# A change to a kernel

A Trainium2 kernel in raw Bass. Each change is traced through the code before it is run; then its result is given, and at the end why.

## The inputs

From the reference program:

~~~python
kernel_name = 'mk_prb_d2_jaxref_r8_a6a3e3'
~~~

The reference program's inputs, by name, type and shape:

~~~text
L0_attn_u: float32 [4, 256, 512]
L0_attn_Lambda_ri: float32 [64, 2]
L0_attn_p_ri: float32 [64, 2]
L0_attn_q_ri: float32 [64, 2]
L0_attn_Vc_ri: float32 [64, 64, 2]
L0_attn_Ct_ri: float32 [1, 64, 2]
L0_attn_Bp: float32 [64, 1]
L0_attn_D: float32 [1]
L0_attn_log_step: float32 [1]
L0_ffn_W_gate: float32 [1376, 512]
L0_ffn_W_up: float32 [1376, 512]
L0_ffn_W_down: float32 [512, 1376]
L1_attn_wq: float32 [512, 6144]
L1_attn_wkv: float32 [512, 8256]
L1_attn_wo: float32 [4096, 512]
L1_ffn_W_base: float32 [512, 512]
L1_ffn_b_base: float32 [512]
L1_ffn_W_gate: float32 [8, 512]
L1_ffn_W_thr: float32 [512]
L1_ffn_b_thr: float32 [1]
L1_ffn_A_w: float32 [8, 16, 512]
L1_ffn_B_w: float32 [8, 512, 16]
~~~

## The kernel

This version passes the check below. Parts that the changes do not touch are left out, as marked.

~~~python
from contextlib import ExitStack
import concourse.bass as bass
from concourse import mybir
P = 128
F32 = mybir.dt.float32
F32R = mybir.dt.float32r
ALU = mybir.AluOpType
ACT = mybir.ActivationFunctionType
AX_X = mybir.AxisListType.X
BATCH, SEQ, DM = 4, 256, 512
TOK = BATCH * SEQ
NT = TOK // P
KD = DM // P
HALF = TOK // 2
TH = NT // 2
# ... lines 16 to 23 left out
NE, RANK = 8, 16
ER = NE * RANK
WC = DM + ER + NE + 2
CUT = 384
# ... lines 28 to 35 left out
         ("S", 4), ("T", 3), ("V", 6), ("V", 7), ("K", 1, 1), ("O", 3)]
for _p, _unit in enumerate([("Q", 2, 0), ("K", 2, 0), ("Q", 2, 1), ("K", 2, 1),
                            ("Q", 3, 0), ("K", 3, 0), ("Q", 3, 1), ("K", 3, 1)], 5):
    START += [("S", _p), ("T", _p - 1), _unit, ("O", _p - 1)]
GROUP = START + [
    ("S", 13), ("T", 12), ("Q", 4, 0), ("O", 12),
    ("S", 14), ("T", 13), ("K", 4, 0), ("O", 13),
    ("S", 15), ("T", 14), ("V", 8), ("O", 14), ("W", 0), ("T", 15), ("V", 9), ("O", 15)] + [("W", t) for t in range(NT)][1:]
LAST_GROUP = START + [
    ("S", 13), ("T", 12), ("A", 0), ("O", 12),
    ("S", 14), ("T", 13), ("A", 1), ("A", 2), ("O", 13),
    ("S", 15), ("T", 14), ("A", 3), ("O", 14), ("A", 4), ("T", 15), ("A", 5), ("O", 15), ("A", 6), ("A", 7)] + [
    ("B", t) for t in range(NT)]
def units(steps):
# ... lines 50 to 56 stand in the diff
          ("N", 14), ("N", 15)]
LAST_SPLITS = [s for s in SPLITS if s[0] != "v" and s not in (("q", 4), ("k", 4))]
NQK = 2 * GH
NVO = GH + KD
RING = 2
def matmul3(nc, out, w_hi, w_lo, x_hi, x_lo, first, last):
    nc.tensor.matmul(out, w_hi, x_hi, start=first, stop=False)
    nc.tensor.matmul(out, w_hi, x_lo, start=False, stop=False)
    return nc.tensor.matmul(out, w_lo, x_hi, start=False, stop=last)
def as_f32(ap):
    return ap.bitcast(F32)
def layer0(nc, sem, shared, ins, ffn_sb, expert_sb, small_sb):
    acc, xT_hi, xT_lo, ident, ident_dram, banks, y_done = shared
    (x, w_gu, w_down, lam, p_ri, q_ri, ct, vc, bp, d_skip, log_step, om_rows, om_cols, tables,
# ... lines 71 to 78 stand in the diff
    wc_stage = tab[:, 0:KD * WC].rearrange("p (k n) -> p k n", k=KD)
# ... lines 80 to 85 stand in the diff
    gw = s4[:, 4, 0:TH * NE].rearrange("p (t e) -> p t e", t=TH)
    x_loaded = [sem(f"x_loaded{t}") for t in range(NT)]
    ident_loaded = sem("ident_loaded")
    gu_loaded = [sem(f"gu_loaded{i}") for i in range(2)]
    wd_loaded = [sem(f"wd_loaded{i}") for i in range(2)]
    s4_loaded = sem("s4_loaded")
    tab_loaded = sem("tab_loaded")
    wc_loaded = sem("wc_loaded")
    bias_loaded = sem("bias_loaded")
    gu_hi_done = sem("gu_hi_done")
    gu_ready = sem("gu_ready")
    gu_used = sem("gu_used")
    wait_passed = sem("wait_passed")
    silu_done = sem("silu_done")
# ... lines 100 to 112 left out
    zeros_set = sem("zeros_set")
# ... lines 114 to 120 left out
    toep_ready = sem("toep_ready")
    x1_done = sem("x1_done")
    comb_hi_done = sem("comb_hi_done")
    comb_ready = sem("comb_ready")
    base_done = sem("base_done")
    hg_done = sem("hg_done")
    base_added = sem("base_added")
    bias_added = sem("bias_added")
    ge_in = sem("ge_in")
    ge_done = sem("ge_done")
    hw_done = sem("hw_done")
    hwT_done = sem("hwT_done")
    hwT_hi_done = sem("hwT_hi_done")
    hwT_lo_done = sem("hwT_lo_done")
# ... lines 135 to 140 stand in the diff
                for j in range(2):
                    n = half * NF + j
                    body(it * 2 + j, n % 2, it + n // 2)
        if end > NF // 2:
            n = half * NF + NF - 1
            body(NF - 1, n % 2, n // 2)
    def sync_program(sp):
        def load_x(t):
            sp.dma_start(acc[:, t, :], x[t * P:(t + 1) * P, :]).then_inc(x_loaded[t], 16)
        def load_gu(f, i, seen):
            sp.wait_ge(gu_ready, seen * 2 + i + 1)
            sp.dma_start(gu_stage[:, i], w_gu[f]).then_inc(gu_loaded[i], 16)
        for t in range(TH):
            load_x(t)
        sp.dma_start(ident[:, :], ident_dram).then_inc(ident_loaded, 16)
# ... lines 156 to 170 left out
        for half in range(2):
# ... lines 172 to 182 left out
        sp.wait_ge(comb_ready, KD + 1)
        sp.wait_ge(xT_done, 2 * NT)
    def gpsimd_program(pool):
        for half in range(2):
            def split_gu(f, i, seen):
                n = seen * 2 + i
                pool.wait_ge(gu_loaded[i], seen * 16 + 16)
                pool.wait_ge(gu_used, n + 1)
                pool.sem_inc(wait_passed, 1)
                nc.gpsimd.tensor_scalar(gu_hi[:, i], gu_stage[:, i], 1.0, 1.0, ALU.mult, ALU.mult).then_inc(gu_hi_done, 1)
                pool.wait_ge(gu_hi_done, n + 1)
                nc.gpsimd.tensor_tensor(gu_lo[:, i], gu_stage[:, i], as_f32(gu_hi[:, i]),
                                        ALU.subtract).then_inc(gu_ready, 1)
            if half:
                ffn_tiles(pool, half, split_gu, 0, 2)
                pool.wait_ge(wc_loaded, 32)
                for k in range(KD):
                    nc.gpsimd.tensor_scalar(wc_hi[:, k], wc_stage[:, k], 1.0, 1.0,
                                            ALU.mult, ALU.mult).then_inc(comb_hi_done, 1)
                    pool.wait_ge(comb_hi_done, k + 1)
                    nc.gpsimd.tensor_tensor(wc_lo[:, k], wc_stage[:, k], as_f32(wc_hi[:, k]),
                                            ALU.subtract).then_inc(comb_ready, 1)
# ... lines 205 to 207 left out
            for c in range(NF):
# ... lines 209 to 215 left out
                nc.gpsimd.tensor_tensor(wd_lo[:, i], wd_stage[:, i], as_f32(wd_hi[:, i]),
                                        ALU.subtract).then_inc(wd_ready, 1)
                if n == 9:
                    pool.wait_ge(toep_copied, 1)
                    nc.gpsimd.affine_select(out=s4[:, 5, 0:P], in_=s4[:, 5, 0:P], compare_op=ALU.is_ge, fill=0.0,
                                            base=0, pattern=[[1, P]], channel_multiplier=-1).then_inc(toep_masked, 1)
        nc.gpsimd.tensor_scalar(wb_hi[:, :], wb_stage, 1.0, 1.0, ALU.mult, ALU.mult).then_inc(comb_hi_done, 1)
        pool.wait_ge(comb_hi_done, KD + 1)
        nc.gpsimd.tensor_tensor(wb_lo[:, :], wb_stage, as_f32(wb_hi[:, :]), ALU.subtract).then_inc(comb_ready, 1)
        pool.wait_ge(bias_loaded, 32)
        for t in range(NT):
            pool.wait_ge(xn_done, NT + t + 1)
            nc.gpsimd.tensor_tensor(acc[:, t, :], acc[:, t, :], bias, ALU.add).then_inc(bias_added, 1)
    def scalar_program(act, ahead):
# ... lines 230 to 234 left out
        def xT_evac(n, bank):
            act.wait_ge(xT_done, n + 1)
            t = n % NT
            nc.scalar.activation(xT_hi[:, :, t * P:(t + 1) * P],
                                 banks[:, bank, :].rearrange("p (k n) -> p k n", k=KD),
                                 ACT.Copy).then_inc(xT_hi_done, 1)
        def ffn(half):
            def silu_tile(f, i, seen):
                n = seen * 2 + i
                act.wait_ge(gu_used, n + 3)
                nc.scalar.activation(work[:, i], banks[:, G + 2 * i], ACT.Silu).then_inc(silu_done, 1)
                act.wait_ge(h_done, n + 3)
                nc.scalar.activation(hT_hi[:, f], work[:, 2 + i], ACT.Copy).then_inc(h_hi_done, 1)
            ffn_tiles(act, half, silu_tile)
        def hg_copy(tiles):
            for n in tiles:
                half, t = n // TH, n % TH
# ... lines 252 to 270 stand in the diff
            xT_evac(t, D + t)
        ffn(0)
        sqrt_var(2)
        for t in range(TH, NT):
            xT_evac(t, G + t - TH)
        act.wait_ge(toep_ready, 1)
        nc.scalar.activation(toep_hi[:, P:], s4[:, 6, :], ACT.Copy).then_inc(toep_ready, 1)
        ffn(1)
        sqrt_var(3)
        for t in range(TH):
            xT_evac(NT + t, G + t)
        sqrt_var(4)
        hg_copy(range(0, 2))
        for t in range(TH, NT):
            xT_evac(NT + t, D + t - TH)
# ... lines 286 to 296 stand in the diff
            chained[0] += 1
            ins.then_inc(dve_chain, 1)
            dve.wait_ge(dve_chain, chained[0])
        nc.vector.memset(gt[:, 8, :], 1.0).then_inc(ones_set, 1)
        dve.sem_inc(h_done, 2)
        dve.sem_inc(gu_ready, 2)
        dve.sem_inc(gu_used, 2)
        nc.vector.memset(as_f32(toep_lo[:, 0:P]), 0.0).then_inc(zeros_set, 1)
        nc.vector.memset(as_f32(toep_hi[:, 0:P]), 0.0)
        def stats(t):
            return nc.vector.bn_stats(st[:, t % TH, :], acc[:, t, :])
        def variance(tiles):
            for t in tiles:
# ... lines 310 to 312 left out
            nc.vector.tensor_scalar(ln[:, 0, js], mv[:, js, 1], EPS, None, ALU.add).then_inc(var_done, 1)
        def inverse_deviation(n, tiles):
# ... lines 315 to 319 left out
            link(nc.vector.tensor_scalar(y, y, -0.5, 1.5, ALU.mult, ALU.add))
            link(nc.vector.tensor_tensor(inv, inv, y, ALU.mult))
        def normalise(tiles):
            for t in tiles:
                j = t % TH
                nc.vector.tensor_scalar(work[:, j], acc[:, t, :], mv[:, j, 0:1], ln[:, 2, j:j + 1],
                                        ALU.subtract, ALU.mult).then_inc(xn_done, 1)
        def norm(n, tiles):
            variance(tiles)
            inverse_deviation(n, tiles)
            normalise(tiles)
# ... lines 331 to 335 left out
        def xT_evac(n, bank):
            dve.wait_ge(xT_hi_done, n + 1)
            cols = slice((n % NT) * P, (n % NT + 1) * P)
            nc.vector.tensor_tensor(xT_lo[:, :, cols], banks[:, bank, :].rearrange("p (k n) -> p k n", k=KD),
                                    as_f32(xT_hi[:, :, cols]), ALU.subtract).then_inc(xT_lo_done, 1)
        def ffn(half, between):
            def h_tile(f, i, seen):
                n = seen * 2 + i
                dve.wait_ge(silu_done, n + 1)
                nc.vector.tensor_tensor(work[:, 2 + i], banks[:, G + 2 * i + 1], work[:, i],
                                        ALU.mult).then_inc(h_done, 1)
                dve.wait_ge(h_hi_done, n + 1)
                nc.vector.tensor_tensor(hT_lo[:, f], work[:, 2 + i], as_f32(hT_hi[:, f]),
                                        ALU.subtract).then_inc(h_lo_done, 1)
            cuts = [0, *sorted(between), NF // 2 + 1]
            for first, end in zip(cuts, cuts[1:]):
                if first in between:
                    between[first]()
                ffn_tiles(dve, half, h_tile, first, end)
        one_m, one_p, w_im, dr, di, sq = (s4[0:NS, i, :] for i in range(6))
        def step_size():
# ... lines 357 to 359 left out
            link(nc.vector.tensor_scalar(n, xx, 1.4426950408889634, 1.5 * 2 ** 23, ALU.mult, ALU.add))
            link(nc.vector.tensor_scalar(n, n, -1.5 * 2 ** 23, None, ALU.add))
            link(nc.vector.scalar_tensor_tensor(r, n, -0.693359375, xx, ALU.mult, ALU.add))
            link(nc.vector.scalar_tensor_tensor(r, n, 2.12194440e-4, r, ALU.mult, ALU.add))
            nc.vector.tensor_scalar(exi[:, :], n, 127.0, 2.0 ** 23, ALU.add, ALU.mult)
            link(nc.vector.tensor_scalar(poly, r, 1 / 5040, 1 / 720, ALU.mult, ALU.add))
            for coef in (1 / 120, 1 / 24, 1 / 6, 1 / 2, 1.0, 1.0):
                link(nc.vector.tensor_scalar(poly, poly, r, coef, ALU.mult, ALU.add))
            link(nc.vector.tensor_scalar(sm[:, 9:10], poly, as_f32(exi[:, :]), 2.0, ALU.mult, ALU.mult))
        def cauchy_d():
            link(nc.vector.tensor_scalar(sm[:, 11:12], sm[:, 0:1], -1.0, None, ALU.mult))
            nc.vector.tensor_scalar(bb[:, 4:5], sm[:, 1:2], -1.0, None, ALU.mult)
            link(nc.vector.tensor_tensor(sm[:, 10:11], sm[:, 11:12], sm[:, 9:10], ALU.subtract))
            link(nc.vector.tensor_scalar(dr, one_m, sm[:, 9:10], None, ALU.mult))
            link(nc.vector.scalar_tensor_tensor(dr, one_p, sm[:, 11:12], dr, ALU.mult, ALU.add))
            link(nc.vector.scalar_tensor_tensor(dr, w_im, sm[:, 1:2], dr, ALU.mult, ALU.add))
            link(nc.vector.tensor_scalar(di, w_im, sm[:, 10:11], None, ALU.mult))
            link(nc.vector.scalar_tensor_tensor(di, one_p, bb[:, 4:5], di, ALU.mult, ALU.add))
        def cauchy_inverse():
            link(nc.vector.tensor_tensor(sq, dr, dr, ALU.mult))
            link(nc.vector.tensor_tensor(one_m, di, di, ALU.mult))
            link(nc.vector.tensor_tensor(sq, sq, one_m, ALU.add))
# ... lines 382 to 384 left out
        def cauchy_numerators():
            for c in range(2):
                link(nc.vector.tensor_tensor(sq[:, 0:NS], vcs[:, c * NS:(c + 1) * NS], bps[:, :], ALU.mult))
                link(nc.vector.tensor_reduce(bb[:, 2 * c:2 * c + 1], sq[:, 0:NS], AX_X, ALU.add))
            nc.vector.tensor_copy(bb[:, 1:2], sm[:, 2:3])
            link(nc.vector.tensor_copy(bb[:, 3:4], sm[:, 3:4]))
            for n, a in enumerate((6, 4)):
                re, im = sm[:, a:a + 1], sm[:, a + 1:a + 2]
                link(nc.vector.tensor_scalar(bb[:, 5:7], bb[:, 0:2], re, None, ALU.mult))
                link(nc.vector.scalar_tensor_tensor(vv[:, 2 * n:2 * n + 2], bb[:, 2:4], im, bb[:, 5:7],
                                                    ALU.mult, ALU.add))
                link(nc.vector.tensor_scalar(bb[:, 5:7], bb[:, 0:2], im, None, ALU.mult))
                link(nc.vector.scalar_tensor_tensor(vv[:, 4 + 2 * n:6 + 2 * n], bb[:, 2:4], re, bb[:, 5:7],
                                                    ALU.mult, ALU.subtract))
# ... lines 399 to 401 left out
        def roots():
            dve.wait_ge(cauchy_done, 1)
            nc.vector.tensor_copy(A[:, :, :], banks[:, D, 0:KD * 8].rearrange("p (t c) -> p t c",
# ... lines 405 to 411 left out
            def cmul(o, u, v, t):
# ... lines 413 to 416 left out
                nc.vector.tensor_tensor(c(o), c(t), c(t + 1), ALU.subtract)
                link(nc.vector.tensor_tensor(c(o + 1), c(t + 2), c(t + 3), ALU.add))
                return c(o), c(o + 1)
            den = cmul(0, (wr, wi), a(3), 8)
            link(nc.vector.tensor_scalar(c(0), c(0), 1.0, None, ALU.add))
# ... lines 422 to 425 left out
            link(nc.vector.tensor_tensor(c(8), c(8), c(9), ALU.add))
# ... lines 427 to 430 left out
            nc.vector.tensor_tensor(c(8), a(0)[0], quo[0], ALU.subtract)
            link(nc.vector.tensor_tensor(c(9), a(0)[1], quo[1], ALU.subtract))
            link(nc.vector.tensor_scalar(cs[:, 8:10, :], cs[:, 8:10, :], 2.0 / DM, None, ALU.mult))
        def phases():
            dve.wait_ge(tab_loaded, 16)
            for t in range(KD):
                re, im = cs[:, 8, t:t + 1], cs[:, 9, t:t + 1]
                nc.vector.tensor_scalar(s4[:, 6, 0:P], cos_t[:, t, 0:P], re, None, ALU.mult)
                link(nc.vector.tensor_scalar(s4[:, 6, P:2 * P], cos_t[:, t, 0:P], im, None, ALU.mult))
                nc.vector.scalar_tensor_tensor(uv[:, 0, t], sin_t[:, t, 0:P], im, s4[:, 6, 0:P], ALU.mult, ALU.add)
                link(nc.vector.scalar_tensor_tensor(uv[:, 1, t], sin_t[:, t, 0:P], re, s4[:, 6, P:2 * P],
                                                    ALU.mult, ALU.subtract))
            dve.sem_inc(uv_done, 1)
        def toeplitz():
            dve.wait_ge(toep_done, 1)
            nc.vector.tensor_copy(s4[:, 5, :], banks[:, G + 1, :]).then_inc(toep_copied, 1)
            dve.wait_ge(toep_masked, 1)
            nc.vector.tensor_copy(s4[:, 6, P:], s4[:, 5, P:])
            nc.vector.scalar_tensor_tensor(s4[:, 6, 0:P], ident[:, :], dsk[:, 0:1], s4[:, 5, 0:P],
                                           ALU.mult, ALU.add).then_inc(toep_ready, 1)
            dve.wait_ge(toep_ready, 2)
            nc.vector.tensor_tensor(toep_lo[:, P:], s4[:, 6, :], as_f32(toep_hi[:, P:]),
                                    ALU.subtract).then_inc(toep_ready, 1)
        def residual(half):
            for t in range(half * TH, half * TH + TH + half):
                if t < half * TH + TH:
                    dve.wait_ge(y_done, t + 1)
                    nc.vector.tensor_tensor(acc[:, t, :], acc[:, t, :], banks[:, D + t % TH, :],
                                            ALU.add).then_inc(x1_done, 1)
                if half and t > TH:
                    dve.wait_ge(x1_done, t)
                    ins = stats(t - 1)
            if half:
                link(ins)
# ... lines 465 to 471 stand in the diff
            nc.vector.tensor_tensor(acc[:, t, CUT:DM], acc[:, t, CUT:DM], banks[:, bank + 1, 0:DM - CUT],
                                    ALU.add).then_inc(base_added, 1)
        def gates(half):
            dve.wait_ge(hg_done, half * TH + TH)
            logits = hg[:, :, ER:ER + NE]
            def wide(i):
                return gt[:, i, :].unsqueeze(2).broadcast_to([P, TH, NE])
            link(nc.vector.tensor_reduce(gt[:, 2, :], logits, AX_X, ALU.max))
            nc.vector.tensor_tensor(ge, logits, wide(2), ALU.subtract).then_inc(ge_in, 1)
            nc.vector.tensor_scalar(gt[:, 0, :], hg[:, :, ER + NE], dsk[:, 1:2], None, ALU.add).then_inc(ge_in, 1)
            dve.wait_ge(ge_done, 2 * half + 2)
            nc.vector.tensor_reduce(gt[:, 3, :], ge, AX_X, ALU.add)
            link(nc.vector.tensor_scalar(gt[:, 4, :], gt[:, 1, :], 1.0, None, ALU.add))
            nc.vector.reciprocal(gt[:, 5, :], gt[:, 3, :])
            link(nc.vector.reciprocal(gt[:, 6, :], gt[:, 4, :]))
            nc.vector.tensor_tensor(gw, ge, wide(5), ALU.mult)
            link(nc.vector.tensor_scalar(gt[:, 6, :], gt[:, 6, :], MAX_THRESHOLD, None, ALU.mult))
            link(nc.vector.tensor_tensor(gw, gw, wide(6), ALU.subtract))
            link(nc.vector.tensor_scalar(gw, gw, 0.0, None, ALU.max))
            link(nc.vector.tensor_reduce(gt[:, 7, :], gw, AX_X, ALU.add))
            link(nc.vector.tensor_scalar(gt[:, 8, :], gt[:, 7, :], 0.0, None, ALU.is_equal))
            link(nc.vector.tensor_tensor(gt[:, 7, :], gt[:, 7, :], gt[:, 8, :], ALU.add))
            link(nc.vector.reciprocal(gt[:, 9, :], gt[:, 7, :]))
# ... lines 495 to 519 stand in the diff
        load_stats(second)
        inverse_deviation(0, first)
# ... lines 522 to 531 stand in the diff
        load_stats(range(TH, NT))
        norm(2, range(TH, NT))
        for t in range(TH, NT):
            xT_evac(t, G + t - TH)
        toeplitz()
        residual(0)
        ffn(1, {})
        for t in range(TH):
            ins = stats(t)
        link(ins)
        norm(3, range(TH))
        for t in range(TH):
            xT_evac(NT + t, G + t)
        residual(1)
        norm(4, range(TH, NT))
        for n in range(2):
            linear_add(n)
        for t in range(TH, NT):
            xT_evac(NT + t, D + t - TH)
        for n in range(2, TH):
            linear_add(n)
# ... lines 553 to 562 stand in the diff
            pe.wait_ge(xn_done, n + 1)
            for k in range(KD):
                ins = nc.tensor.transpose(banks[:, bank, k * P:(k + 1) * P],
                                          work[:, n % TH, k * P:(k + 1) * P], ident[:, :])
            ins.then_inc(xT_done, 1)
        def gate_up(half):
            def tile(f, i, seen):
                n = seen * 2 + i
                pe.wait_ge(gu_ready, n + 3)
                pe.wait_ge(h_done, n + 1)
                for m in range(2):
                    for k in range(KD):
                        cols = slice(half * HALF, (half + 1) * HALF)
                        ins = matmul3(nc, banks[:, G + 2 * i + m], gu_hi[:, i, m, k], gu_lo[:, i, m, k],
                                      xT_hi[:, k, cols], xT_lo[:, k, cols], k == 0, k == KD - 1)
                ins.then_inc(gu_used, 1)
            return tile
        def down(half, chunks):
            for c in chunks:
# ... lines 582 to 584 left out
                for t in range(TH):
                    cols = slice(t * P, (t + 1) * P)
                    ins = matmul3(nc, banks[:, D + t], hT_hi[:, c, cols], hT_lo[:, c, cols],
                                  wd_hi[:, n % 2], wd_lo[:, n % 2], c == 0, False)
                ins.then_inc(wd_used, 1)
        def convolve(half):
            pe.wait_ge(toep_ready, 3)
            for t in range(half * TH, half * TH + TH):
                cols = slice(t * P, (t + 1) * P)
                for j in range(KD):
                    lo = min(j * P, DM - 2 * P)
                    src = slice(P + lo - j * P, P + DM - j * P)
                    ins = matmul3(nc, banks[:, D + t % TH, lo:DM], xT_hi[:, j, cols], xT_lo[:, j, cols],
                                  toep_hi[:, src], toep_lo[:, src], False, j == KD - 1)
# ... lines 599 to 647 stand in the diff
        for t in range(KD):
            out = banks[:, D, 8 * t:8 * t + 8]
            nc.tensor.matmul(out, s4[0:NS, 3, t * P:(t + 1) * P], vv[:, 0:8], start=True, stop=False)
            ins = nc.tensor.matmul(out, s4[0:NS, 4, t * P:(t + 1) * P], vv[:, 8:16], start=False, stop=True)
        ins.then_inc(cauchy_done, 1)
        ffn_tiles(pe, 0, gate_up(0), 5, 6)
        pe.wait_ge(cauchy_read, 1)
        down(0, range(0, 6))
        for t in range(TH, NT):
            transposes(t, G + t - TH)
        down(0, range(6, 8))
        pe.wait_ge(xT_lo_done, NT)
        pe.wait_ge(uv_done, 1)
        for i, table in enumerate((cos_t, sin_t)):
            for t in range(KD):
                ins = nc.tensor.matmul(banks[:, G + 1, :], uv[:, i, t], table[:, t, :],
                                       start=i + t == 0, stop=i * KD + t == 2 * KD - 1)
        ins.then_inc(toep_done, 1)
        down(0, range(8, NF))
        convolve(0)
        ffn_tiles(pe, 1, gate_up(1), 0, 6)
        pe.wait_ge(x1_done, TH)
        down(1, range(0, 6))
        for t in range(TH):
            transposes(NT + t, G + t)
        down(1, range(6, NF))
        convolve(1)
        for n in range(2):
            linear(n)
        pe.wait_ge(x1_done, NT)
        for t in range(TH, NT):
# ... lines 679 to 689 stand in the diff
    acc, xT_hi, xT_lo, ident, ident_dram, banks, y_done = shared
    w_qk, w_v, w_o, mask_dram, out = ins
    oT_hi, oT_lo, wo_hi, wo_lo = late_sb
    (qT_hi, qT_lo, kT_hi, kT_lo, v_hi, v_lo, q_full, k_full, v_full, p_full, wqk_stage, wvo_stage, wqk_hi, wqk_lo,
     wv_hi, wv_lo, prob, pT_hi, pT_lo, mask, top, total, inv) = attention_sb
    G, S, T, O = 0, 4, 6, 7
    mask_loaded = sem("mask_loaded")
    qk_loaded = [sem(f"qk_loaded{i}") for i in range(RING)]
    vo_loaded = [sem(f"vo_loaded{i}") for i in range(RING)]
    qk_ready = sem("qk_ready")
    vo_ready = sem("vo_ready")
    unit_free = sem("unit_free")
    oT_ready = sem("oT_ready")
    QK0, VO0, FREE0, OT0 = 2 * RING, RING, GBANKS, 1
# ... lines 704 to 730 left out
    def unit_bank(n):
        return banks[:, G + (n - 1) % GBANKS]
# ... lines 733 to 736 left out
    def unit_parts(step, bank):
        if step[0] == "V":
            b = step[1] // 2 % BATCH
            return (bank, v_hi[:, b], v_lo[:, b]), None
        two = slice(2 * step[2], 2 * step[2] + 2)
        tiles = bank.rearrange("p (b r n) -> p b r n", b=2, r=2)
        if step[0] == "Q":
            return (tiles[:, :, 1], qT_hi[:, two], qT_lo[:, two]), (tiles[:, :, 0], q_full[:, two])
        cols = slice(step[2] * HALF, (step[2] + 1) * HALF)
        return (bank, kT_hi[:, cols], kT_lo[:, cols]), (tiles[:, :, 0], k_full[:, two])
# ... lines 747 to 749 left out
    def sync_program(sp):
# ... lines 751 to 767 left out
        for t in range(NT):
            sp.wait_ge(unit_free, (NG - 1) * NU + unit(LAST_GROUP, ("B", t)) + FREE0)
            sp.dma_start(out[t * P:(t + 1) * P, :], acc[:, t, :]).then_inc(out_done, 16)
        sp.wait_ge(out_done, 16 * NT)
    def gpsimd_program(pool):
        def split(src, hi, lo, count, ready):
            nc.gpsimd.tensor_scalar(hi, src, 1.0, 1.0, ALU.mult, ALU.mult).then_inc(split_hi, 1)
            pool.wait_ge(split_hi, count)
            nc.gpsimd.tensor_tensor(lo, src, as_f32(hi), ALU.subtract).then_inc(ready, 1)
        pool.wait_ge(qk_loaded[0], 16)
        for m in range(2):
            split(wqk_stage[:, 0, m], wqk_hi[:, 0, m], wqk_lo[:, 0, m], m + 1, qk_ready)
        for k in range(KD):
            pool.wait_ge(vo_loaded[k % RING], 16 * (k // RING + 1))
            split(wvo_stage[:, k % RING], wv_hi[:, k], wv_lo[:, k], 2 + k + 1, vo_ready)
        def group(g, splits):
            pieces = 2 + KD
            for kind, n in splits:
# ... lines 786 to 805 left out
                split(src, hi, lo, g * (NQK + NVO) + pieces, ready)
        groups(pool, group, SPLITS, LAST_SPLITS)
    def unit_evac_hi(act, n, g, step):
        (src, hi, _), whole = unit_parts(step, unit_bank(n))
        act.wait_ge(unit_done, g * NU + n)
        if whole:
            nc.scalar.activation(whole[1], whole[0], ACT.Copy)
        nc.scalar.activation(hi, src, ACT.Copy).then_inc(unit_hi, 1)
    def unit_evac_lo(dve, n, split_n, g, step):
        (src, hi, lo), _ = unit_parts(step, unit_bank(n))
        dve.wait_ge(unit_hi, g * n_split_units + split_n)
        nc.vector.tensor_tensor(lo, src, as_f32(hi), ALU.subtract).then_inc(unit_free, 1)
# ... lines 818 to 836 left out
    def scalar_program(act):
        def exps(g, p):
            act.wait_ge(s_top, g * PAIRS + p + 1)
            for r, pr, _, _ in row_tiles(p):
# ... lines 841 to 843 left out
        def group(g, steps):
            for step in steps:
# ... lines 846 to 849 left out
                elif step[0] == "T":
                    p = step[1]
                    act.wait_ge(t_done, g * PAIRS + p + 1)
                    nc.scalar.activation(p_full[:, p % 2], banks[:, T, 2 * P:3 * P], ACT.Copy)
                    nc.scalar.activation(pT_hi[:, p % 2], banks[:, T, 0:2 * P], ACT.Copy).then_inc(pT_hi_done, 1)
                    if p + 1 < PAIRS:
                        exps(g, p + 1)
                elif step[0] == "O" and step[1] % 2:
                    h, half = step[1] // BATCH, step[1] % BATCH // 2
                    act.wait_ge(o_done, g * PAIRS + step[1] + 1)
                    nc.scalar.activation(oT_hi[:, h, half * HALF:(half + 1) * HALF], banks[:, O],
                                         ACT.Copy).then_inc(oT_hi_done, 1)
        groups(act, group, GROUP, LAST_GROUP)
    def vector_program(dve):
# ... lines 864 to 866 left out
        def group(g, steps):
            for step in steps:
                if step[0] == "S":
# ... lines 870 to 872 left out
                    for r, pr, sc, ma in row_tiles(p):
                        ins = nc.vector.tensor_tensor_reduce(out=pr, in0=sc, in1=ma, scale=-QK_SCALE, scalar=3e38,
                                                             op0=ALU.add, op1=ALU.min,
# ... lines 876 to 883 left out
                elif step[0] in "WAB":
                    t, n = step[1], unit(steps, step)
                    dve.wait_ge(unit_done, g * NU + n)
                    nc.vector.tensor_tensor(acc[:, t, :], acc[:, t, :], unit_bank(n), ALU.add).then_inc(unit_free, 1)
                elif step[0] == "T":
                    p = step[1]
                    dve.wait_ge(pT_hi_done, g * PAIRS + p + 1)
                    nc.vector.tensor_tensor(pT_lo[:, p % 2], banks[:, T, 0:2 * P],
                                            as_f32(pT_hi[:, p % 2]), ALU.subtract).then_inc(pT_ready, 1)
                    if p + 1 < PAIRS:
                        inverse(g, p + 1)
                elif step[0] == "O" and step[1] % 2:
                    h, half = step[1] // BATCH, step[1] % BATCH // 2
                    cols = slice(half * HALF, (half + 1) * HALF)
                    dve.wait_ge(oT_hi_done, g * (PAIRS // 2) + step[1] // 2 + 1)
                    nc.vector.tensor_tensor(oT_lo[:, h, cols], banks[:, O], as_f32(oT_hi[:, h, cols]),
                                            ALU.subtract).then_inc(oT_ready, 1)
        dve.wait_ge(mask_loaded, 16)
        groups(dve, group, GROUP, LAST_GROUP)
    def project(pe, n, g, step):
        kind, h, half = step
        m, cols = "QK".index(kind), slice(half * HALF, (half + 1) * HALF)
        pe.wait_ge(unit_free, g * NU + n - GBANKS + FREE0)
        pe.wait_ge(qk_ready, g * NQK + 2 * h + m + 1 + QK0)
        for k in range(KD):
            ins = matmul3(nc, unit_bank(n), wqk_hi[:, h % RING, m, k], wqk_lo[:, h % RING, m, k],
                          xT_hi[:, k, cols], xT_lo[:, k, cols], k == 0, k == KD - 1)
        ins.then_inc(unit_done, 1)
    def values_or_output(pe, u, g, step):
        kind, n = step
        cols = slice(n % NT * P, (n % NT + 1) * P)
        pe.wait_ge(unit_free, g * NU + u - GBANKS + FREE0)
        heads = range(GH)
        if kind == "V":
            if n in (0, 1, NT, NT + 1):
                pe.wait_ge(vo_ready, g * NVO + (vo_piece("v", KD - 1) + 1 if n >= NT else KD) + VO0)
            left, right = (xT_hi, xT_lo), (wv_hi, wv_lo)
# ... lines 921 to 925 left out
        for k in heads:
            ins = matmul3(nc, unit_bank(u), left[0][:, k, cols], left[1][:, k, cols],
                          right[0][:, k], right[1][:, k], k == heads.start, k == heads.stop - 1)
        ins.then_inc(unit_done, 1)
    def tensor_program(pe):
        def group(g, steps):
            for step in steps:
# ... lines 933 to 947 left out
                elif kind == "T":
                    pe.wait_ge(norm_done, g * PAIRS + n + 1)
                    for block in range(3):
                        part = slice(block * P, (block + 1) * P)
                        ins = nc.tensor.transpose(banks[:, T, part], prob[:, n % 2, part], ident[:, :])
                    ins.then_inc(t_done, 1)
                elif kind == "O":
# ... lines 955 to 960 left out
                    cols = slice(b % 2 * SEQ, (b % 2 + 1) * SEQ)
                    d = slice(h * DH, (h + 1) * DH)
                    matmul3(nc, banks[:, O, cols], v_hi[:, b, d], v_lo[:, b, d], pT_hi[:, n % 2], pT_lo[:, n % 2],
                            True, False)
                    ins = nc.tensor.matmul(banks[:, O, cols.start + P:cols.stop], v_full[:, b, d], p_full[:, n % 2],
# ... lines 966 to 977 left out
def build(nc, x, w_gu, w_down, lam, p_ri, q_ri, ct, vc, bp, d_skip, log_step, om_rows, om_cols, tables,
          w_comb, b_base, b_thr, w_expb, w_qk, w_v, w_o, identity, mask, out):
    with ExitStack() as ctx:
        def place(stack, *tensors):
            return [stack.enter_context(nc.sbuf_tensor(name, shape, dt)) for name, shape, dt in tensors]
        def split(name, shape):
            return (f"{name}_hi", shape, F32R), (f"{name}_lo", shape, F32R)
        def sem(name):
            return ctx.enter_context(nc.semaphore(name))
        acc, xT_hi, xT_lo, ident = place(ctx, ("acc", [P, NT, DM], F32), *split("xT", [P, KD, TOK]),
                                         ("ident", [P, P], F32))
        small_sb = place(ctx, ("vcs", [NS, 2 * NS], F32), ("bps", [NS, NS], F32), ("sm", [NS, 12], F32),
                         ("ex", [NS, 4], F32), ("exi", [NS, 1], mybir.dt.int32), ("bb", [NS, 8], F32),
                         ("vv", [NS, 16], F32), ("omc", [P, 2, KD], F32), ("cs", [P, 12, KD], F32),
                         ("A", [P, KD, 8], F32), ("dsk", [P, 2], F32), ("st", [P, TH, 6], F32),
                         ("mv", [P, TH, 2], F32), ("ln", [P, 4, TH], F32), ("gt", [P, 10, TH], F32))
# ... lines 994 to 1002 stand in the diff
                           ("work", [P, 4, DM], F32), *split("toep", [P, P + DM]),
                           ("tab", [P, 2 * KD * DM], F32))
        attention_sb = place(ctx, *split("qT", [P, BATCH, P]), *split("kT", [P, TOK]),
                             *split("v", [P, BATCH, GH * DH]), ("q_full", [P, BATCH, P], F32),
                             ("k_full", [P, BATCH, P], F32), ("v_full", [P, BATCH, GH * DH], F32),
                             ("p_full", [P, 2, P], F32),
                             ("wqk_stage", [P, RING, 2, KD, DH], F32), ("wvo_stage", [P, RING, DM], F32),
                             *split("wqk", [P, RING, 2, KD, DH]), *split("wv", [P, KD, GH * DH]),
                             ("prob", [P, 2, 3 * P], F32),
                             *split("pT", [P, 2, 2 * P]), ("mask", [P, 2 * P], F32),
                             ("top", [P, 2, 2], F32), ("total", [P, 2, 2], F32), ("inv", [P, 2, 2], F32))
        banks = ctx.enter_context(nc.psum_tensor("banks", [P, 8, DM], F32))
        shared = (acc, xT_hi, xT_lo, ident, identity, banks, sem("y_done"))
        (sync_0, gpsimd_0, scalar_0, vector_0, tensor_0) = layer0(
            nc, sem, shared, (x, w_gu, w_down, lam, p_ri, q_ri, ct, vc, bp, d_skip, log_step, om_rows, om_cols,
                              tables, w_comb, b_base, b_thr, w_expb), ffn_sb, expert_sb, small_sb)
# ... lines 1019 to 1022 left out
        def _(sp):
# ... lines 1024 to 1026 left out
        def _(pool):
# ... lines 1028 to 1030 left out
        def _(act):
            scalar_0(act, lambda *part: scalar_ahead(act, *part))
            scalar_1(act)
        @block.vector
        def _(dve):
            credits(dve)
            vector_0(dve, lambda *part: vector_ahead(dve, *part))
            vector_1(dve)
        @block.tensor
        def _(pe):
            tensor_0(pe, lambda *part: tensor_ahead(pe, *part))
            tensor_1(pe)
def constants():
    import numpy as np
    f = np.arange(DM)
    w = np.exp(-2j * np.pi * f / DM)
    om_rows = np.stack([1 - w.real, 1 + w.real, w.imag]).astype(np.float32)
    om_cols = np.stack([1 + w.real, w.imag]).astype(np.float32).reshape(2, KD, P).transpose(2, 0, 1)
    turn = 2 * np.pi * (f[:, None] * f[None, :] % DM) / DM
    tables = np.stack([np.cos(turn), np.sin(turn)]).astype(np.float32)
    tables = tables.reshape(2, KD, P, DM).transpose(2, 0, 1, 3).reshape(P, 2 * KD * DM)
# ... lines 1052 to 1055 left out
def layout(a):
# ... lines 1057 to 1061 left out
    wq = a["L1_attn_wq"].reshape(DM, HEADS, 192)[:, :, :DH].reshape(DM, HEADS * DH)
    wk, wv = a["L1_attn_wkv"][:, :HEADS * DH], a["L1_attn_wkv"][:, HEADS * DH:2 * HEADS * DH]
    comb = np.concatenate([a["L1_ffn_W_base"], a["L1_ffn_A_w"].reshape(ER, DM), a["L1_ffn_W_gate"],
                           a["L1_ffn_W_thr"][None], np.zeros((1, DM), np.float32)])
    return {
        "x": a["L0_attn_u"].reshape(TOK, DM),
        "w_gu": np.stack([chunks(gate, NF), chunks(up, NF)], axis=2),
        "w_down": down.T.reshape(NF, P, DM),
# ... lines 1070 to 1072 left out
        "w_comb": comb.T.reshape(KD, P, WC), "b_base": a["L1_ffn_b_base"], "b_thr": a["L1_ffn_b_thr"],
        "w_expb": a["L1_ffn_B_w"].transpose(0, 2, 1).reshape(ER, DM),
        "w_qk": np.stack([chunks(wq, HEADS), chunks(wk, HEADS)], axis=2),
        "w_v": wv.reshape(KD, P, NG, GH * DH).transpose(2, 0, 1, 3),
        "w_o": a["L1_attn_wo"].reshape(HEADS, DH, DM),
# ... lines 1078 to 1080 left out
def kernel(**inputs):
# ... lines 1082 to 1090 left out
    out = nc.dram_tensor("out", (TOK, DM), F32, kind="ExternalOutput").ap()
    build(nc, *args, out)
    r = run_bass_kernel_spmd(nc, [arrays], core_ids=[0])
    return r.results[0]["out"].reshape(BATCH, SEQ, DM)
~~~

## The check

Each version is built for the chip and then run in the instruction-level simulator with its race detector on. The run must end, and the outputs must be finite and agree with the reference within bounds. A version can fail by a data race, a semaphore race, a deadlock, NaN or inf, wrong values, a read of memory that it has not written, or a refusal by the build. The simulator fills memory that was never written with NaN and refuses most reads of bytes that still belong to an earlier tile.

## Change 1, to the kernel above

~~~diff
--- before.py
+++ after.py
@@ -50,7 +50,7 @@
     return [s for s in steps if s[0] in "QKVWAB"]
 NU = len(units(GROUP))
 GBANKS = 4
-WARM_UP = 11
+WARM_UP = 17, 10
 SPLITS = [("q", 1), ("k", 1), ("N", 0), ("o", 0), ("N", 1), ("q", 2), ("N", 2), ("k", 2), ("N", 3), ("o", 1),
           ("N", 4), ("o", 2), ("N", 5), ("q", 3), ("N", 6), ("k", 3), ("N", 7), ("o", 3), ("N", 8), ("v", 0),
           ("N", 9), ("v", 1), ("N", 10), ("q", 4), ("N", 11), ("v", 2), ("N", 12), ("k", 4), ("N", 13), ("v", 3),
@@ -71,8 +71,7 @@
      w_comb, b_base, b_thr, w_expb) = ins
     G, D = 0, 4
     (hT_hi, hT_lo, gu_stage, gu_hi, gu_lo, wd_stage, wd_hi, wd_lo, work, toep_hi, toep_lo, tab) = ffn_sb
-    wc_hi, wc_lo, wb_hi, wb_lo, s4, hwT_hi, hwT_lo, uv_place = expert_sb
-    uv = uv_place[:, 0:2 * KD * P].rearrange("p (a t j) -> p a t j", a=2, t=KD)
+    wc_hi, wc_lo, wb_hi, wb_lo, s4, hwT_hi, hwT_lo, _ = expert_sb
     vcs, bps, sm, ex, exi, bb, vv, omc, cs, A, dsk, st, mv, ln, gt = small_sb
     cos_t = tab[:, 0:KD * DM].rearrange("p (t l) -> p t l", t=KD)
     sin_t = tab[:, KD * DM:].rearrange("p (t l) -> p t l", t=KD)
@@ -80,6 +79,7 @@
     wb_stage = tab[:, KD * WC:KD * WC + DM]
     bias = s4[:, 7, :]
     om = s4[0:NS, 0:3, :]
+    uv = s4[:, 0:2, :].rearrange("p a (t j) -> p a t j", t=KD)
     hg = s4[:, 0:2, :].rearrange("p a b -> p (a b)")[:, 0:TH * (WC - DM)].rearrange("p (t n) -> p t n", t=TH)
     hw = s4[:, 2, :].rearrange("p (t n) -> p t n", t=TH)
     ge = s4[:, 3, 0:TH * NE].rearrange("p (t e) -> p t e", t=TH)
@@ -135,6 +135,10 @@
     moe_done = sem("moe_done")
     moe_added = sem("moe_added")
     dve_chain = sem("dve_chain")
+    def linear_bank(n):
+        return G + 2 * (n % 2) if n < NT - 2 else D + 2 * (n % 2)
+    def expert_bank(n):
+        return D + 1 + n % 3
     def ffn_tiles(eng, half, body, first=0, end=NF // 2 + 1):
         if first < min(end, NF // 2):
             with eng.Fori(first, min(end, NF // 2)) as it:
@@ -252,19 +256,18 @@
                 act.wait_ge(base_done, n + 1)
                 if half:
                     act.wait_ge(hw_done, 1)
-                nc.scalar.activation(hg[:, t, :], banks[:, G + 2 * (n % 2) + 1, DM - CUT:WC - CUT],
+                nc.scalar.activation(hg[:, t, :], banks[:, linear_bank(n) + 1, DM - CUT:WC - CUT],
                                      ACT.Copy).then_inc(hg_done, 1)
         def gate_exps(half):
             act.wait_ge(ge_in, 2 * half + 2)
             nc.scalar.activation(ge, ge, ACT.Exp).then_inc(ge_done, 1)
             nc.scalar.activation(gt[:, 1, :], gt[:, 0, :], ACT.Exp, scale=-1.0).then_inc(ge_done, 1)
         def hwT_evac(half):
-            for t in range(TH):
-                n = half * TH + t
-                act.wait_ge(hwT_done, n + 1)
-                if n >= 2:
-                    act.wait_ge(moe_done, n - 1)
-                nc.scalar.activation(hwT_hi[:, t % 2], banks[:, D + t % 2, 0:P], ACT.Copy).then_inc(hwT_hi_done, 1)
+            act.wait_ge(hwT_done, half + 1)
+            if half:
+                act.wait_ge(moe_done, TH)
+            nc.scalar.activation(hwT_hi[:, :], banks[:, D, :].rearrange("p (t n) -> p t n", t=TH),
+                                 ACT.Copy).then_inc(hwT_hi_done, 1)
         sqrt_var(0, slice(0, 2))
         sqrt_var(1, slice(2, TH))
         for t in range(TH):
@@ -286,11 +289,12 @@
         hg_copy(range(2, TH))
         gate_exps(0)
         hg_copy(range(TH, NT))
-        ahead(0, 2)
+        gate_exps(1)
+        ahead(0, 1)
         hwT_evac(0)
-        gate_exps(1)
-        ahead(2, 4)
+        ahead(1, 3)
         hwT_evac(1)
+        ahead(3, 4)
     def vector_program(dve, ahead):
         chained = [0]
         def link(ins):
@@ -465,7 +469,7 @@
             else:
                 dve.wait_ge(x1_done, TH)
         def linear_add(n):
-            t, bank = n, G + 2 * (n % 2)
+            t, bank = n, linear_bank(n)
             dve.wait_ge(hg_done, n + 1)
             dve.wait_ge(bias_added, n + 1)
             nc.vector.tensor_tensor(acc[:, t, 0:CUT], acc[:, t, 0:CUT], banks[:, bank, 0:CUT], ALU.add)
@@ -495,25 +499,21 @@
             link(nc.vector.tensor_scalar(gt[:, 9, :], gt[:, 9, :], SCALING, None, ALU.mult))
             link(nc.vector.tensor_tensor(gw, gw, wide(9), ALU.mult))
             if half:
-                dve.wait_ge(hwT_done, TH)
+                dve.wait_ge(hwT_done, 1)
             for t in range(TH):
                 ins = nc.vector.tensor_tensor(hw[:, t, :].rearrange("p (e r) -> p e r", e=NE),
                                               hg[:, t, 0:ER].rearrange("p (e r) -> p e r", e=NE),
                                               gw[:, t, :].unsqueeze(2).broadcast_to([P, NE, RANK]), ALU.mult)
             ins.then_inc(hw_done, 1)
+        def hwT_evac(half):
+            dve.wait_ge(hwT_hi_done, half + 1)
+            nc.vector.tensor_tensor(hwT_lo[:, :], banks[:, D, :].rearrange("p (t n) -> p t n", t=TH),
+                                    as_f32(hwT_hi[:, :]), ALU.subtract).then_inc(hwT_lo_done, 1)
         def experts_add(half):
-            for t in range(TH):
-                n = half * TH + t
-                dve.wait_ge(hwT_hi_done, n + 1)
-                nc.vector.tensor_tensor(hwT_lo[:, t % 2], banks[:, D + t % 2, 0:P],
-                                        as_f32(hwT_hi[:, t % 2]), ALU.subtract).then_inc(hwT_lo_done, 1)
-                if t:
-                    expert_out(n - 1)
-            expert_out(half * TH + TH - 1)
-        def expert_out(n):
-            dve.wait_ge(moe_done, n + 1)
-            nc.vector.tensor_tensor(acc[:, n, :], acc[:, n, :], banks[:, D + 2 + n % 2, :],
-                                    ALU.add).then_inc(moe_added, 1)
+            for n in range(half * TH, half * TH + TH):
+                dve.wait_ge(moe_done, n + 1)
+                nc.vector.tensor_tensor(acc[:, n, :], acc[:, n, :], banks[:, expert_bank(n), :],
+                                        ALU.add).then_inc(moe_added, 1)
         first, second = range(0, 2), range(2, TH)
         load_stats(first)
         variance(first)
@@ -522,10 +522,10 @@
         normalise(first)
         variance(second)
         inverse_deviation(1, second)
-        normalise(second[:1])
-        xT_evac(0, D)
-        normalise(second[1:])
-        for t in range(1, TH):
+        for t in first:
+            xT_evac(t, D + t)
+        normalise(second)
+        for t in second:
             xT_evac(t, D + t)
         ffn(0, {1: step_size, 2: cauchy_d, 3: cauchy_inverse, 4: cauchy_numerators, 5: roots})
         phases()
@@ -553,10 +553,13 @@
         gates(0)
         for n in range(TH, NT):
             linear_add(n)
+        gates(1)
+        hwT_evac(0)
         ahead(0, 2)
         experts_add(0)
-        gates(1)
-        ahead(2, 4)
+        ahead(2, 3)
+        hwT_evac(1)
+        ahead(3, 4)
         experts_add(1)
     def tensor_program(pe, ahead):
         def transposes(n, bank):
@@ -599,49 +602,56 @@
                 ins.then_inc(y_done, 1)
         def linear(n):
             cols = slice(n * P, (n + 1) * P)
-            bank = G + 2 * (n % 2)
+            bank = linear_bank(n)
             pe.wait_ge(comb_ready, KD)
             pe.wait_ge(xT_lo_done, NT + max(n + 1, TH))
-            if n >= 2:
+            if 2 <= n < NT - 2:
                 pe.wait_ge(base_added, n - 1)
             for b, part in ((bank, slice(0, CUT)), (bank + 1, slice(CUT, WC))):
                 for k in range(KD):
                     ins = matmul3(nc, banks[:, b, 0:part.stop - part.start], xT_hi[:, k, cols], xT_lo[:, k, cols],
                                   wc_hi[:, k, part], wc_lo[:, k, part], k == 0, k == KD - 1)
             ins.then_inc(base_done, 1)
+        def gated_transposes(half):
+            pe.wait_ge(hw_done, half + 1)
+            pe.wait_ge(*((hwT_lo_done, 1) if half else (base_added, NT - 1)))
+            for t in range(TH):
+                ins = nc.tensor.transpose(banks[:, D, t * P:(t + 1) * P], hw[:, t, :], ident[:, :])
+            ins.then_inc(hwT_done, 1)
         def experts(half):
-            for t in range(TH + 1):
+            pe.wait_ge(hwT_lo_done, half + 1)
+            pe.wait_ge(comb_ready, KD + 1)
+            pe.wait_ge(base_added, NT)
+            for t in range(TH):
                 n = half * TH + t
-                if t < TH:
-                    pe.wait_ge(hw_done, half + 1)
-                    if n >= 2:
-                        pe.wait_ge(hwT_lo_done, n - 1)
-                    nc.tensor.transpose(banks[:, D + t % 2, 0:P], hw[:, t, :], ident[:, :]).then_inc(hwT_done, 1)
-                if t:
-                    expert_product(n - 1)
-        def expert_product(n):
-            i = n % 2
-            pe.wait_ge(hwT_lo_done, n + 1)
-            pe.wait_ge(comb_ready, KD + 1)
-            if n >= 2:
-                pe.wait_ge(moe_added, n - 1)
-            matmul3(nc, banks[:, D + 2 + i], hwT_hi[:, i], hwT_lo[:, i], wb_hi[:, :], wb_lo[:, :],
-                    True, True).then_inc(moe_done, 1)
-        pe.wait_ge(zeros_set, 1)
-        for _ in range(WARM_UP):
-            nc.tensor.matmul(banks[:, G, 0:P], as_f32(toep_lo[:, 0:P]), as_f32(toep_lo[:, 0:P]), start=True, stop=True)
-        pe.wait_ge(ident_loaded, 16)
-        for t in range(TH):
-            transposes(t, D + t)
-        pe.wait_ge(gu_ready, 3)
-        for part in range(2):
+                if n >= 3:
+                    pe.wait_ge(moe_added, n - 2)
+                matmul3(nc, banks[:, expert_bank(n), :], hwT_hi[:, t], hwT_lo[:, t], wb_hi[:, :], wb_lo[:, :],
+                        True, True).then_inc(moe_done, 1)
+        def warm_up(count):
+            for _ in range(count):
+                nc.tensor.matmul(banks[:, G + 3, 0:P], as_f32(toep_lo[:, 0:P]), as_f32(toep_lo[:, 0:P]),
+                                 start=True, stop=True)
+        def first_tile(m, part):
             cols = slice(part * (HALF // 2), (part + 1) * (HALF // 2))
             pe.wait_ge(xT_lo_done, (part + 1) * TH // 2)
-            for m in range(2):
-                for k in range(KD):
-                    ins = matmul3(nc, banks[:, G + m, cols], gu_hi[:, 0, m, k], gu_lo[:, 0, m, k],
-                                  xT_hi[:, k, cols], xT_lo[:, k, cols], k == 0, k == KD - 1)
-        ins.then_inc(gu_used, 1)
+            for k in range(KD):
+                ins = matmul3(nc, banks[:, G + m, cols], gu_hi[:, 0, m, k], gu_lo[:, 0, m, k],
+                              xT_hi[:, k, cols], xT_lo[:, k, cols], k == 0, k == KD - 1)
+            return ins
+        pe.wait_ge(zeros_set, 1)
+        warm_up(WARM_UP[0])
+        pe.wait_ge(ident_loaded, 16)
+        for t in range(2):
+            transposes(t, D + t)
+        warm_up(WARM_UP[1])
+        pe.wait_ge(gu_ready, 3)
+        first_tile(0, 0)
+        for t in range(2, TH):
+            transposes(t, D + t)
+        first_tile(1, 0)
+        first_tile(0, 1)
+        first_tile(1, 1).then_inc(gu_used, 1)
         gate_up(0)(1, 1, 0)
         ffn_tiles(pe, 0, gate_up(0), 1, 5)
         pe.wait_ge(cauchy_in, 1)
@@ -679,11 +689,14 @@
             transposes(NT + t, D + t - TH)
         for n in range(2, NT):
             linear(n)
-        pe.wait_ge(base_added, NT - 1)
-        ahead(0, 2)
+        pe.wait_ge(base_added, NT - 2)
+        ahead(0, 1)
+        gated_transposes(0)
+        ahead(1, 2)
         experts(0)
-        pe.wait_ge(base_added, NT)
-        ahead(2, 4)
+        ahead(2, 3)
+        gated_transposes(1)
+        ahead(3, 4)
         experts(1)
     return sync_program, gpsimd_program, scalar_program, vector_program, tensor_program
 def attention(nc, sem, shared, ins, late_sb, attention_sb):
@@ -994,9 +1007,9 @@
         with ExitStack() as late:
             late_sb = place(late, *split("oT", [P, GH, TOK]), *split("wo", [P, GH, DM]))
         shared_bytes = 4 * 2 * (GH * TOK + GH * DM)
-        expert_bytes = 4 * (2 * KD * WC + 2 * DM + 8 * DM + 2 * 2 * P)
+        expert_bytes = 4 * (2 * KD * WC + 2 * DM + 8 * DM + 2 * TH * P)
         expert_sb = place(ctx, *split("wc", [P, KD, WC]), *split("wb", [P, DM]), ("s4", [P, 8, DM], F32),
-                          *split("hwT", [P, 2, P]), ("uv", [P, (shared_bytes - expert_bytes) // 4], F32))
+                          *split("hwT", [P, TH, P]), ("rest", [P, (shared_bytes - expert_bytes) // 4], F32))
         with ExitStack() as early:
             ffn_sb = place(early, *split("hT", [P, NF, HALF]), ("gu_stage", [P, 2, 2, KD, P], F32),
                            *split("gu", [P, 2, 2, KD, P]), ("wd_stage", [P, 2, DM], F32), *split("wd", [P, 2, DM]),
~~~

### Trace

**1. The diff, hunk by hunk.**
- `WARM_UP` becomes 17, 10.
- `uv` moves from `uv_place` to s4 rows 0-1.
- New `linear_bank` and `expert_bank`. NT=8, TH=4, D=4, so linear n=6 uses banks 4,5 and n=7 uses 6,7. Experts use 5,6,7 in turn.
- ACT: `hg_copy` bank, one `hwT_evac` per half, `gate_exps(1)` and `ahead` slices reordered.
- DVE: `linear_add` bank, `gates` waits `hwT_done` 1, new `hwT_evac`, `experts_add`; the first evacuations and `normalise(second)` are reordered.
- PE: `linear`, `gated_transposes`, `experts`, `warm_up`, `first_tile`, and the tail order.
- `hwT` grows to [P, TH, P]; `rest` replaces the `uv` tensor.

**2. Start of PE.** Warm-ups write bank 3 from `toep_lo[:, 0:P]` after `zeros_set`. Nobody reads them, and the first tile in bank 3 opens with start=True. PE then transposes tiles 0 and 1 into banks 4 and 5, and waits `gu_ready` 3. Does `first_tile(0, 0)` deadlock? It needs `xT_lo_done` 2, and DVE evacuates `first` before `normalise(second)`. Transposes 2 and 3 need `xn_done` 3 and 4, which follow on DVE. `first_tile(0, 1)` needs 4. There is no cycle.

**3. Accumulation in bank 0.** `first_tile(0, 0)` closes columns 0:256 at k=3. `first_tile(0, 1)` opens columns 256:512 with start. The Trainium skill's PSUM page says such a start clears bits over the bank, not data. The first group is complete, so its sums stay. `gu_used` goes to 3 on the last product, after both banks are complete.

**4. `uv` in s4 rows 0-1.** `one_m` and `one_p` are read by DVE in the printed Cauchy steps, before `roots` and `phases`. Every element of `uv` is written by the four trips of `phases` before `uv_done`. PE reads it before `toep_done`. The next writer is ACT's `hg_copy`, behind `base_done`, which PE raises later. The shape is [P, 2, 4, 128]. This is closed by `act.wait_ge(base_done, n + 1)`.

**5. Space.** `expert_bytes` rises by 4·2·2·128 = 2048, and `rest` shrinks by the same amount. With four heads per group (inferred) the shared size is 49152 and the expert size 45376, leaving 944 floats. The total is unchanged. The larger hwT aliases more of `wo_lo`, but its first split follows ("N", 0) on Pool. The omitted lines there cannot be checked.

**6. Linear, n=2 to 7.** n=2 waits `base_added` 1, and n=5 waits 4. n=6 writes banks 4,5 without a `base_added` wait: does that overwrite transposed tiles? `xT_lo_done` ≥ 8+7 covers the evacuations of banks 4, 5 and 6. n=7 waits 16, which covers bank 7. `hg_copy` and `linear_add` use the same `linear_bank`, and `linear_add` waits `hg_done`, so each `base_added` also covers ACT's read.

**7. First ahead unit.** PE waits `base_added` 6, so tiles 0 to 5 are out of banks 0-3 before attention unit 1 uses bank 0.

**8. `gates(1)` moved up.** DVE waits `hg_done` 8, raises `ge_in` to 4, and ACT answers with `gate_exps(1)`. Then `dve.wait_ge(hwT_done, 1)` protects `hw`. PE reaches that increment after ahead unit 1 and `base_added` 7, both independent of `gates(1)`. Bank 4, last used by linear 6, is free at 7. ACT takes unit 1, then `hwT_evac(0)`. No cycle forms.

**9. hwT ordering.** ACT copies bank 4 (hi_done 1), DVE subtracts (lo_done 1), PE runs `experts(0)`. The second transposes wait lo_done 1, so both readers of bank 4 are finished. ACT's second write of `hwT_hi` waits `moe_done` 4, which implies PE's reads and, through lo_done 1, DVE's read. DVE's second write of `hwT_lo` follows the same chain. The [P,4,128] views match.

**10. Expert banks.** n=0,1,2,3 use banks 5,6,7,5. n=3 waits `moe_added` 1; n=4 (bank 6) waits 2; n=7 (bank 6) waits 5, exactly the previous owner n=4. The first use of 5-7 waits `base_added` 8. `acc` is ordered by the same wait.

**11. Ahead order.** Unit 2: PE before `experts(0)`, ACT in `ahead(1, 3)`, DVE in `ahead(0, 2)`. Unit 3: PE after `experts(0)`, whose n=3 needs only `moe_added` 1, and DVE gets there after unit 2. Unit 4: ACT and DVE both take `hwT_evac(1)` first, as PE takes `gated_transposes(1)` first. No deadlock.

**12. Leaving layer 0: who frees banks 5, 6 and 7?** The last experts are n=5 (bank 7), n=6 (bank 5), n=7 (bank 6). PE's last layer-0 wait is `moe_added` 5, which covers only n=0 to 4. DVE may still be reading 7, 5 and 6 when PE enters attention. Attention has `G, S, T, O = 0, 4, 6, 7`, which gives scores banks 4 and 5. T writes bank 6 after `norm_done`. That should follow DVE's score work after `experts_add(1)`, so T and O are covered. Scores have no such predecessor. In the removed code banks 4,5 held only transposes, and `pe.wait_ge(hwT_lo_done, n + 1)` had drained both.

**13. Can a unit wait save bank 5?** Unit 5 needs `unit_free` 5, which DVE gives in `ahead(0, 2)`; units 6 to 8 are also met by slices before `experts_add(1)`. Only unit 9 would order PE behind it. The printed row at S(4) is S(p), T(p-1), three units (V6, V7, K(1,1)), O(p-1). Run backwards, it likely puts S(0) and S(1) ahead of unit 9. S(1) comes before T(0). The scores' own wait and exact bank are in omitted lines. A ring-of-two wait on an earlier pair is vacuous for pair 1, and layer 1 does not receive `moe_added`. The PSUM page names a TensorE write against a VectorE read of one bank and quadrant as a collision.

**14. Weighing.** The new layer-0 chains close, with no deadlock, space fault or stale value in printed lines. The open place is bank 5: DVE's add of expert tile 6 against PE's scores for pair 1 (or pair 0, if one pair spans both banks), with no printed wait between them. The forecast is a data race in PSUM. The reservation is the omitted score branch, which could hold an ordering wait.

Verdict before the run: it fails with a data race (chance of passing: 36 in 100).

### Result

The version failed with a data race.

~~~text
PsumBankConflict: PSUM bank conflict (core 0): PE WRITE(banks) and the earlier DVE READ(banks) both use PSUM bank 5, partitions 0-31, and nothing orders them: the earlier instruction is DVE instruction #319 and engine PE is only synchronized with DVE instructions through #317.
Prior Instruction I-2234 : DVE TensorTensor wait:S[moe_done]>=7 out=[dt.float32@acc_set+3072:[[4096, 128], [1, 512]]] in=[dt.float32@acc_set+3072:[[4096, 128], [1, 512]], dt.float32@banks_set+2560:[[4096, 128], [1, 512]]] op=AluOpType.add  update:S[moe_added]++1
Current Instruction I-3969 :  PE Matmult out=[dt.float32@banks_set+2560:[[4096, 128], [1, 128]]] in=[dt.float32@k_full_set+128:[[512, 128], [1, 128]], dt.float32@q_full_set+128:[[512, 128], [1, 128]]] start_tensor_calc=True stop_tensor_calc=True tile_size=(128, 128) tile_position=(0, 0) 
~~~

## Trying a fix

Steps 12 to 14 found this: DVE's add behind `moe_done` 7 reads expert tile 6 in bank 5, while PE's `k_full`/`q_full` product writes it. PE must wait for that add; `moe_added` at `NT`, after `experts(1)`, also covers tile 7 in bank 6.

~~~diff
--- before.py
+++ after.py
@@ -699,4 +699,5 @@
         ahead(3, 4)
         experts(1)
+        pe.wait_ge(moe_added, NT)
     return sync_program, gpsimd_program, scalar_program, vector_program, tensor_program
 def attention(nc, sem, shared, ins, late_sb, attention_sb):
~~~

The eighth `moe_added` follows every DVE read of banks 5, 6 and 7, so no attention product can meet an expert read. The new wait cannot deadlock on printed lines: DVE reaches `experts_add(1)` after unit 4, and PE has issued unit 4 and all eight expert products before waiting. Bank 4 is already drained by `hwT_lo_done` 2. What remains is a fault hidden in omitted attention lines or the aliased SBUF, which seems unlikely. Chance of passing: 88 in 100.

The patched version passed the check.

The run confirms that the wait removes the race and does not deadlock; it was not run on a chip. The patch cures the fault. `NT - 1` would already cover bank 5; tile 7 in bank 6 is likely ordered through `norm_done`. PE gives up overlapping its first scores with the last adds. A different rotation in `expert_bank` alone would not replace the wait: PE's last wait leaves the adds of tiles 5, 6 and 7 open, and any rotation over banks 5, 6 and 7 puts one of those three tiles in bank 5. Keeping all three out of bank 5 with only banks 6 and 7 for them would also need the `moe_added` waits in `experts` changed, which is untested.

## Why change 1 failed

The deciding rule is from the Trainium skill's PSUM page: a TensorE write and a VectorE read of one bank and quadrant must be ordered. Before the change the adds read banks 6 and 7. Banks 4 and 5 held transposes, which `pe.wait_ge(hwT_lo_done, n + 1)` drained, finally at 8. On a chip an overlap raises `PSUM_COLLISION` and can corrupt the read; whether the two meet in time was not tested.

The trace in hindsight. The forecast was right, and by the real cause. Steps 12 and 13 decided it and hold: the first counted what PE's last wait covers, the second found that `unit_free` gives no order in time.

Step 13 rested on a guess about the left-out start of `START` and the left-out score branch, and step 14 left pair 0 or pair 1 open. The result settles that no wait in the score branch ordered the two instructions, and the operand offsets of 128 make pair 1 likely. Step 12's view that banks 6 and 7 are covered rested on `norm_done`. It is not contradicted, and the patched version does not test it, since its wait covers both banks. Step 5's four heads per group was an inference, and its unprinted Pool lines stay unchecked.

To carry over. When a change rotates the last tiles of one phase over more PSUM banks, list the banks still being read after the producer's final wait, and find the wait that orders each before the next phase's first write to it.
